# A change to a kernel

A Trainium2 kernel in raw Bass. Each change is traced through the code before it is run; then its result is given, and at the end why.

## The inputs

The reference program's inputs, by name, type and shape:

~~~text
x: float32 [8, 1024, 512]
ctx_1024: float32 [8, 1601, 512]
mask_SxS2_bk0: bool [1024, 1601]
g_xattn: float32 [1]
g_ffn: float32 [1]
L0_xattn_Wq: float32 [512, 512]
L0_xattn_bq: float32 [512]
L0_xattn_Wk: float32 [512, 512]
L0_xattn_bk: float32 [512]
L0_xattn_Wv: float32 [512, 512]
L0_xattn_bv: float32 [512]
L0_ffn_w_router: float32 [512]
L0_ffn_W1: float32 [512, 2048]
L0_ffn_b1: float32 [2048]
L0_ffn_W2: float32 [2048, 512]
L0_ffn_b2: float32 [512]
~~~

## The kernel

This version passes the check below. Parts that the changes do not touch are left out, as marked.

~~~python
from contextlib import ExitStack
import concourse.bass as bass
from concourse import mybir
F32 = mybir.dt.float32
F16 = mybir.dt.float16
U8 = mybir.dt.uint8
I32 = mybir.dt.int32
U32 = mybir.dt.uint32
ALU = mybir.AluOpType
ACT = mybir.ActivationFunctionType
AX = mybir.AxisListType
P = 128
BANK = 512
EPS = 1e-5
S_LN = 2.0 ** 2
S_A = 2.0 ** 4
S_W = 2.0 ** 8
S_Q = S_LN * S_A
S_CTX = 2.0 ** 4
S_P = 2.0 ** 12
S_OUT = 2.0 ** -2
S_G = 2.0 ** 6
# ... lines 23 to 32 left out
def share_banks(steps, banks, is_split):
    uses = {b: 0 for b in banks}
    splits = {b: 0 for b in banks}
    dealt = []
    for k, step in enumerate(steps):
        b = banks[k % len(banks)]
        uses[b] += 1
        splits[b] += is_split(step)
        dealt.append((step, b, uses[b], splits[b]))
    return {step: Bank(b, n, uses[b], m, splits[b]) for step, b, n, m in dealt}
def wait_apart(eng, sem, value, passed):
    eng.wait_ge(sem, value)
    eng.sem_inc(passed, 1)
def flamingo_gated_layer(nc, x, ctx_in, mask, g_xattn, g_ffn, Wq, bq, Wk, bk, Wv, bv, w_router, W1, b1, W2, b2, out):
    B, S, D = x.shape
    K = ctx_in.shape[1]
    F = W1.shape[1]
    TOP = S // 2
    DC = D // P
    QT = S // P
    HALF = S // 2
    KB = (K + P - 1) // P
    TAIL = KB - 1
# ... lines 56 to 63 left out
    K_EXP = 1.0 / (D ** 0.5) / (S_Q * S_CTX)
    h2_rows = nc.dram_tensor("h2_rows", [B * S, D], F32, kind="Internal").ap()
    slot_table = nc.dram_tensor("slot_table", [B * TOP, 2], F32, kind="Internal").ap()
    out_rows = out.rearrange("b s d -> (b s) d")
    with ExitStack() as whole:
# ... lines 69 to 84 left out
        tanh_f = keep("tanh_f", [P, 1], F32)
# ... lines 86 to 90 left out
        waits_passed = sem("waits_passed")
        with ExitStack() as part:
            def sb(name, shape, dt):
                return part.enter_context(nc.sbuf_tensor(name, shape, dt))
# ... lines 95 to 124 left out
            with nc.Block() as block:
# ... lines 126 to 142 left out
                def _(act):
                    with nc.allow_non_contiguous_dma(reason="a few hundred bias values, once"):
# ... lines 145 to 152 left out
                    nc.scalar.activation(tanh_f[:], gf_col[:], ACT.Tanh).then_inc(s_tanh, 1)
                    act.wait_ge(s_wv, 16)
                    nc.scalar.activation(wv_hi[:], wv_in[:], ACT.Copy, scale=S_W).then_inc(s_hi, 1)
                    for c in range(DC):
                        act.wait_ge(s_mm, c + 1)
                        nc.scalar.activation(a_hi[:, c, :], ps[c][:], ACT.Copy, scale=S_A).then_inc(s_hi, 1)
                    act.wait_ge(s_mm, DC + 2)
                    nc.scalar.activation(r_hi[:], ps[5][:, 0:DC], ACT.Copy, scale=S_W).then_inc(s_hi, 1)
                    act.wait_ge(s_mask, 16)
                    nc.scalar.activation(unseen[:], mask_in[:], ACT.Copy, scale=-1.0, bias=1.0).then_inc(s_hi, 1)
# ... lines 163 to 190 left out
                def _(dve):
# ... lines 192 to 200 left out
                    nc.vector.scalar_tensor_tensor(out=wv_lo[:], in0=wv_in[:], scalar=S_W, in1=wv_hi[:],
                                                   op0=ALU.mult, op1=ALU.subtract).then_inc(s_lo, 1)
                    for c in range(DC):
                        dve.wait_ge(s_hi, c + 2)
                        nc.vector.scalar_tensor_tensor(out=a_lo[:, c, :], in0=ps[c][:], scalar=S_A,
                                                       in1=a_hi[:, c, :], op0=ALU.mult,
                                                       op1=ALU.subtract).then_inc(s_lo, 1)
                    dve.wait_ge(s_mm, DC + 1)
                    nc.vector.tensor_scalar(q_bias[:], ps[4][:, 0:DC], S_Q, None, ALU.mult).then_inc(s_lo, 1)
                    dve.wait_ge(s_hi, DC + 2)
                    nc.vector.scalar_tensor_tensor(out=r_lo[:], in0=ps[5][:, 0:DC], scalar=S_W, in1=r_hi[:],
                                                   op0=ALU.mult, op1=ALU.subtract).then_inc(s_lo, 1)
                    dve.wait_ge(s_mm, DC + 3)
                    nc.vector.tensor_scalar(r_bias[:], ps[6][:, 0:1], S_Q * S_CTX, None,
                                            ALU.mult).then_inc(s_lo, 1)
                    dve.wait_ge(s_tanh, 2)
                    nc.vector.tensor_scalar(tanh_x[:], tanh_gx[:], 1.0 / (S_OUT * S_W), None,
                                            ALU.mult).then_inc(s_lo, 1)
                    nc.vector.tensor_scalar(bv_row[:], bv_in[:], tanh_gx[:], None, ALU.mult).then_inc(s_lo, 1)
# ... lines 220 to 223 left out
        with ExitStack() as part:
            def sb(name, shape, dt):
                return part.enter_context(nc.sbuf_tensor(name, shape, dt))
            def psem(name):
                return part.enter_context(nc.semaphore(name))
            x_in = [sb(f"x_in{s}", [P, D], F32) for s in range(2)]
            x_res = [sb(f"x_res{s}", [P, D], F32) for s in range(4)]
            h2 = [sb(f"h2_{s}", [P, D], F32) for s in range(2)]
            hT_hi = sb("hT_hi", [P, DC, S], F16)
            hT_lo = sb("hT_lo", [P, DC, S], F16)
            qT_hi = sb("qT_hi", [P, DC, S], F16)
            qT_lo = sb("qT_lo", [P, DC, S], F16)
            prob = [sb(f"prob{s}", [P, K], F32) for s in range(2)]
            pT_hi = sb("pT_hi", [P, KB, S], F16)
            pT_lo = sb("pT_lo", [P, KB, S], F16)
            c_in = [sb(f"c_in{s}", [P, D], F32) for s in range(4)]
            c_hi = sb("c_hi", [P, KB, D], F16)
            c_lo = sb("c_lo", [P, KB, D], F16)
            cT_hi = sb("cT_hi", [P, DC, K + 1], F16)
            cT_lo = sb("cT_lo", [P, DC, K + 1], F16)
# ... lines 244 to 252 stand in the diff
            rmax = [sb(f"rmax_{s}", [P, 1], F32) for s in range(2)]
            smax = [sb(f"smax_{s}", [P, 1], F32) for s in range(2)]
            shift = [sb(f"shift{s}", [P, 1], F32) for s in range(2)]
            rsum = [sb(f"rsum_{s}", [P, 1], F32) for s in range(2)]
            rinv = [sb(f"rinv_{s}", [P, 1], F32) for s in range(2)]
            o_scale = sb("o_scale", [P, QT], F32)
            junk = sb("junk", [P, D], F16)
            router8 = sb("router8", [P, QT], F32)
            full = [psem(f"bank_full{k}") for k in range(8)]
            hi_out = [psem(f"bank_hi_out{k}") for k in range(8)]
# ... lines 263 to 266 left out
            h2_stored = [psem(f"h2_stored{s}") for s in range(2)]
# ... lines 268 to 274 left out
            chunk_max = psem("chunk_max")
            row_max = psem("row_max")
            held_max = psem("held_max")
            shift_ready = psem("shift_ready")
            probs_ready = psem("probs_ready")
            row_sum = psem("row_sum")
            row_inv = psem("row_inv")
            scale_ready = psem("scale_ready")
            xbias_ready = psem("xbias_ready")
            ln2_stats = psem("ln2_stats")
# ... lines 285 to 290 stand in the diff
            r_kept = psem("router_kept")
            presets = psem("presets")
            def early_first():
                steps = [("stats", 0), ("stats", 1)]
                for t in range(QT):
# ... lines 296 to 302 stand in the diff
                    t = 4 * h
                    return ([("OT", h, 0)] + e * [("norm", t)] + [("OT", h, 1)]
# ... lines 305 to 311 stand in the diff
                        steps.append(("PT", t - 1))
                steps += e * [("stats", 0), ("stats", 1)]
                steps += contexts(0) + [("PT", QT - 1)] + e * [("norm", 3)] + [("O", 0)] + e * [("hT", 3)]
                for t in range(1, 4):
# ... lines 316 to 330 stand in the diff
                    if s[0] in ("S", "PT"):
                        out_ += [s + (c,) for c in range(NCH + 1)]
                    elif s[0] in ("Q", "R", "OT", "O"):
# ... lines 334 to 340 stand in the diff
                return b * QT + t + 1
            def is_drained(eng, step, b):
                g = at[step]
                eng.wait_ge(drained[g.index], g.use(b) + 1)
            def is_full(eng, step, b):
                g = at[step]
                eng.wait_ge(full[g.index], g.use(b))
            def is_free(eng, step, b):
                g = at[step]
                eng.wait_ge(drained[g.index], g.use(b))
# ... lines 351 to 369 left out
            def blocks_of(c):
                return range(c * CB, (c + 1) * CB) if c < NCH else range(TAIL, KB)
# ... lines 372 to 378 left out
            with nc.Block() as block:
                @block.sync
                def _(sp):
# ... lines 382 to 385 left out
                    def load_c(b, j, used):
                        rows = P if j < TAIL else TW
                        def slot_free():
                            if not isinstance(used, int) or used > 0:
                                sp.wait_ge(c_used[j % 4], used)
                        def load():
                            slot_free()
                            sp.dma_start(c_in[j % 4][0:rows, :], ctx_in[bass.ds(b, 1), j * P:j * P + rows, :]
                                         .rearrange("o p d -> p (o d)")).then_inc(c_loaded[j % 4], 16)
                        if j == TAIL:
                            load()
                        else:
                            with sp.If(seen[j // CB] > 0):
                                load()
                            with sp.Else():
                                slot_free()
                                sp.sem_inc(c_loaded[j % 4], 16)
                    def load_xres(b, t):
                        sp.wait_ge(y_stored[t % 4], 16 * (QT // 4 * b + t // 4 + 1))
                        sp.dma_start(x_res[t % 4][:], x[bass.ds(b, 1), t * P:(t + 1) * P, :]
                                     .rearrange("o p d -> p (o d)")).then_inc(xres_loaded[t % 4], 16)
                    def early_step(b, s):
# ... lines 408 to 416 stand in the diff
                        for j in range(4):
                            load_c(b, j, 0)
# ... lines 419 to 425 stand in the diff
                                load_x(b + 1, t)
                            for j in range(4):
                                load_c(b + 1, j, c_uses[j] * (b + 1))
# ... lines 429 to 435 stand in the diff
                                sp.wait_ge(h2_ready, turn(b, t))
                                sp.dma_start(h2_rows[bass.ds(b * S + t * P, P), :],
                                             h2[t % 2][:]).then_inc(h2_stored[t % 2], 16)
                                sp.wait_ge(y_ready, turn(b, t))
                                sp.dma_start(out_rows[bass.ds(b * S + t * P, P), :],
                                             x_res[t % 4][:]).then_inc(y_stored[t % 4], 16)
                                if t + 4 < QT:
                                    load_xres(b, t + 4)
                    over_batches(sp, early, main)
                    for s in range(4):
                        sp.wait_ge(y_stored[s], 16 * (QT // 4 * B + 1))
                    for s in range(2):
                        sp.wait_ge(h2_stored[s], 16 * (QT // 2 * B + 1))
                @block.gpsimd
                def _(pool):
# ... lines 451 to 453 left out
                    for s in range(4):
                        pool.sem_inc(y_stored[s], 16)
                    for s in range(2):
                        pool.sem_inc(h2_stored[s], 16)
                    def rstd(b, t, mv, rs, moments, eps_in, ready):
                        wait_apart(pool, moments, turn(b, t), waits_passed)
                        nc.gpsimd.tensor_scalar(rs[:], mv[:, 1:2], EPS, None, ALU.add).then_inc(eps_in, 1)
                        pool.wait_ge(eps_in, turn(b, t))
                        nc.gpsimd.tensor_tensor(rs[:], rs[:], minus_half[:], ALU.pow).then_inc(ready, 1)
                    def step(b, s):
                        if s[0] == "stats":
                            t = s[1]
                            rstd(b, t, mv1[t % 2], rs1[t % 2], ln1_moments, ln1_eps, ln1_rstd)
                    def early(b):
                        for s in early_first():
                            step(b, s)
                    def main(b, steps):
                        for s in steps:
                            if s[0] == "O":
                                t = s[1]
# ... lines 474 to 480 stand in the diff
                @block.tensor
                def _(pe):
                    seen = [pe.value_load(seen_flags[0:1, c:c + 1], min_val=0, max_val=1) for c in range(NCH + 1)]
                    def products(dst, pairs, start=True, stop=True):
                        n = 3 * len(pairs)
                        k = 0
                        for sh, sl, mh, ml in pairs:
                            for st, mo in ((sh, mh), (sh, ml), (sl, mh)):
                                last = pe.matmul(dst, st, mo, start=start and k == 0,
# ... lines 490 to 492 left out
                    def Q(b, s):
                        _, h, c = s
                        g = at[s]
                        is_drained(pe, ("hT", 4 * h + 3), b)
# ... lines 497 to 501 left out
                    def R(b, s):
# ... lines 503 to 517 left out
                    def pass_on(b, s, c):
                        is_free(pe, s + (c,), b)
                        pe.sem_inc(full[at[s + (c,)].index], 1)
                    def S_(b, s):
                        t = s[1]
                        if t == 0:
                            pe.wait_ge(c_used[TAIL % 4], c_uses[TAIL % 4] * (b + 1))
                        if t % 4 == 0:
                            is_drained(pe, ("Q", t // 4, DC - 1), b)
# ... lines 527 to 541 left out
                    def PT(b, s):
                        pe.wait_ge(probs_ready, turn(b, s[1]))
# ... lines 544 to 550 left out
                    def OT(b, s):
                        _, h, c = s
                        g = at[s]
                        if c == 0:
                            is_drained(pe, ("PT", 4 * h + 3, NCH), b)
# ... lines 556 to 568 left out
                    def O(b, s):
                        t = s[1]
                        g = at[s]
                        if t % 4 == 0:
                            is_drained(pe, ("OT", t // 4, DC - 1), b)
# ... lines 574 to 577 left out
                    def hT(b, s):
                        t = s[1]
                        g = at[s]
                        pe.wait_ge(h_ready, turn(b, t))
# ... lines 582 to 593 left out
                        return last
                    def ctx(b, s):
                        j = s[1]
                        g = at[s]
                        pe.wait_ge(c_loaded[j % 4], 16 * (c_uses[j % 4] * b + j // 4 + 1))
                        is_free(pe, s, b)
                        if j == TAIL:
                            ctx_turned(s).then_inc(full[g.index], 1)
                        else:
                            with pe.If(seen[j // CB] > 0):
# ... lines 604 to 611 stand in the diff
                                does_early[s[0]](b, s)
                    def main(b, steps):
                        for s in steps:
                            if s[0] in does:
                                does[s[0]](b, s)
                            elif s[0] in does_early:
                                does_early[s[0]](b + 1, s)
                    over_batches(pe, early, main)
                @block.scalar
                def _(act):
                    seen = [act.value_load(seen_flags[0:1, c:c + 1], min_val=0, max_val=1) for c in range(NCH + 1)]
                    act.wait_ge(presets, 4)
                    def Q(b, s):
# ... lines 625 to 627 left out
                        nc.scalar.activation(qT_hi[:, c, h * HALF:(h + 1) * HALF], ps[g.index][:], ACT.Identity,
                                             bias=q_bias[:, c:c + 1]).then_inc(hi_out[g.index], 1)
                    def S_(b, s):
                        t = s[1]
                        def exp(c):
                            act.wait_ge(shift_ready, turn(b, t))
                            return nc.scalar.activation(prob[t % 2][:, cols(c)], prob[t % 2][:, cols(c)], ACT.Exp,
                                                        bias=shift[t % 2][:], scale=K_EXP,
# ... lines 636 to 638 left out
                    def PT(b, s):
                        t = s[1]
                        q = slice(t * P, (t + 1) * P)
                        def taken(c):
                            g = at[s + (c,)]
                            is_full(act, s + (c,), b)
                            nc.scalar.activation(pT_hi[:, c * CB:(c + 1) * CB, q],
                                                 ps[g.index][:, 0:CW].rearrange("p (j q) -> p j q", j=CB),
                                                 ACT.Copy, scale=S_P).then_inc(hi_out[g.index], 1)
                        def passed(c):
                            is_full(act, s + (c,), b)
                            act.sem_inc(hi_out[at[s + (c,)].index], 1)
                        over_chunks(act, seen, taken, passed)
                        g = at[s + (NCH,)]
                        is_full(act, s + (NCH,), b)
                        nc.scalar.activation(pT_hi[0:TW, TAIL, q], ps[g.index][0:TW, 0:P],
                                             ACT.Copy, scale=S_P).then_inc(hi_out[g.index], 1)
                    def OT(b, s):
                        _, h, c = s
                        g = at[s]
# ... lines 659 to 664 stand in the diff
                        is_full(act, s, b)
                        nc.scalar.activation(hT_hi[:, :, t * P:(t + 1) * P],
                                             ps[g.index][:].rearrange("p (c q) -> p c q", c=DC),
                                             ACT.Copy, scale=S_LN).then_inc(hi_out[g.index], 1)
                    def ctx(b, s):
                        j = s[1]
                        g = at[s]
                        w = P if j < TAIL else TW
                        def arrived():
                            act.wait_ge(c_loaded[j % 4], 16 * (c_uses[j % 4] * b + j // 4 + 1))
                            is_full(act, s, b)
                        def split():
                            arrived()
                            nc.scalar.activation(cT_hi[:, :, j * P:j * P + w],
                                                 ps[g.index][:].rearrange("p (c k) -> p c k", c=DC)[:, :, 0:w],
                                                 ACT.Copy, scale=S_CTX)
                            nc.scalar.activation(c_hi[0:w, j, :], c_in[j % 4][0:w, :], ACT.Copy,
                                                 scale=S_CTX).then_inc(hi_out[g.index], 1)
                        if j == TAIL:
                            split()
                        else:
                            with act.If(seen[j // CB] > 0):
                                split()
# ... lines 688 to 695 stand in the diff
                                does_early[s[0]](b, s)
                    def main(b, steps):
                        for k, s in enumerate(steps):
                            if s[0] == "S" and steps[k + 1][0] == "PT":
                                PT(b, steps[k + 1])
                                S_(b, s)
                            elif s[0] == "PT" and steps[k - 1][0] == "S":
                                continue
                            elif s[0] in does:
                                does[s[0]](b, s)
                            elif s[0] in does_early:
                                does_early[s[0]](b + 1, s)
                    over_batches(act, early, main)
                @block.vector
                def _(dve):
# ... lines 711 to 716 stand in the diff
                                                              op0=ALU.mult, op1=ALU.subtract)
                    def Q(b, s):
                        _, h, c = s
                        g = at[s]
                        q = slice(h * HALF, (h + 1) * HALF)
                        hi_is_out(dve, s, b)
                        nc.vector.scalar_tensor_tensor(out=qT_lo[:, c, q], in0=ps[g.index][:],
                                                       scalar=q_bias[:, c:c + 1], in1=qT_hi[:, c, q], op0=ALU.add,
                                                       op1=ALU.subtract).then_inc(drained[g.index], 1)
                    def R(b, s):
                        g = at[s]
                        is_full(dve, s, b)
                        nc.vector.tensor_scalar(r_all[:], ps[g.index][:, 0:QT], S_A * S_CTX / S_W, r_bias[:],
                                                ALU.mult, ALU.add).then_inc(drained[g.index], 1)
                    def S_(b, s):
                        t = s[1]
                        def masked(c, w):
                            g = at[s + (c,)]
                            return nc.vector.scalar_tensor_tensor(
                                out=prob[t % 2][:, cols(c)], in0=unseen[:, t, cols(c)], scalar=MASKED,
                                in1=ps[g.index][:, 0:w], op0=ALU.mult, op1=ALU.add)
# ... lines 738 to 745 left out
                        def passed(c):
                            is_full(dve, s + (c,), b)
                            dve.sem_inc(drained[at[s + (c,)].index], 1)
# ... lines 749 to 752 left out
                        dve.wait_ge(chunk_max, turn(b, t))
                        nc.vector.tensor_reduce(rmax[t % 2][:], cmax[t % 2][:], AX.X, ALU.max).then_inc(row_max, 1)
                        dve.wait_ge(row_max, turn(b, t))
                        if t == 0:
                            is_drained(dve, ("R",), b)
                        nc.vector.tensor_scalar(smax[t % 2][:], rmax[t % 2][:], FLOOR, r_all[:, t:t + 1], ALU.max,
                                                ALU.add).then_inc(held_max, 1)
                        dve.wait_ge(held_max, turn(b, t))
                        nc.vector.tensor_scalar(shift[t % 2][:], smax[t % 2][:], r_all[:, t:t + 1], -K_EXP, ALU.subtract,
                                                ALU.mult).then_inc(shift_ready, 1)
                    def PT(b, s):
# ... lines 764 to 771 left out
                        def passed(c):
                            hi_is_out(dve, s + (c,), b)
                            dve.sem_inc(drained[at[s + (c,)].index], 1)
# ... lines 775 to 779 left out
                        nc.vector.tensor_reduce(rsum[t % 2][:], csum[t % 2][:], AX.X, ALU.add).then_inc(row_sum, 1)
                        dve.wait_ge(row_sum, turn(b, t))
                        nc.vector.reciprocal(rinv[t % 2][:], rsum[t % 2][:]).then_inc(row_inv, 1)
                        dve.wait_ge(row_inv, turn(b, t))
                        nc.vector.tensor_scalar(o_scale[:, t:t + 1], rinv[t % 2][:], tanh_x[:], None,
                                                ALU.mult).then_inc(scale_ready, 1)
                    def OT(b, s):
# ... lines 787 to 790 left out
                        lo_half(qT_lo[:, c, q], ps[g.index][:], S_OUT / (S_P * S_CTX),
                                qT_hi[:, c, q]).then_inc(drained[g.index], 1)
                    def O(b, s):
                        t = s[1]
                        g = at[s]
                        xr = x_res[t % 4]
                        is_full(dve, s, b)
                        dve.wait_ge(xbias_ready, turn(b, t))
                        dve.wait_ge(scale_ready, turn(b, t))
                        nc.vector.scalar_tensor_tensor(out=xr[:], in0=ps[g.index][:], scalar=o_scale[:, t:t + 1],
# ... lines 801 to 826 stand in the diff
                        dve.wait_ge(x_loaded[t % 2], 16 * (QT // 2 * b + t // 2 + 1))
                        nc.vector.bn_stats(st1[t % 2][:], x_in[t % 2][:]).then_inc(ln1_stats, 1)
                        wait_apart(dve, ln1_stats, turn(b, t), waits_passed)
                        nc.vector.bn_aggr(mv1[t % 2][:], st1[t % 2][:]).then_inc(ln1_moments, 1)
                    def norm(b, s):
                        t = s[1]
                        dve.wait_ge(ln1_rstd, turn(b, t))
                        nc.vector.tensor_scalar(x_in[t % 2][:], x_in[t % 2][:], mv1[t % 2][:, 0:1], rs1[t % 2][:],
                                                ALU.subtract, ALU.mult).then_inc(h_ready, 1)
                    def hT(b, s):
# ... lines 837 to 842 left out
                    def ctx(b, s):
# ... lines 844 to 846 left out
                        def arrived():
                            dve.wait_ge(c_loaded[j % 4], 16 * (c_uses[j % 4] * b + j // 4 + 1))
# ... lines 849 to 852 left out
                                    ps[g.index][:].rearrange("p (c k) -> p c k", c=DC)[:, :, 0:w], S_CTX,
                                    cT_hi[:, :, j * P:j * P + w]).then_inc(drained[g.index], 1)
                            lo_half(c_lo[0:w, j, :], c_in[j % 4][0:w, :], S_CTX,
                                    c_hi[0:w, j, :]).then_inc(c_used[j % 4], 1)
                        if j == TAIL:
                            split()
                        else:
                            with dve.If(seen[j // CB] > 0):
                                split()
                            with dve.Else():
# ... lines 863 to 870 stand in the diff
                    def main(b, steps):
                        for s in steps:
                            if s[0] in does:
                                does[s[0]](b, s)
                            else:
                                does_early[s[0]](b + 1, s)
                    over_batches(dve, early, main)
        with ExitStack() as part:
            def sb(name, shape, dt):
                return part.enter_context(nc.sbuf_tensor(name, shape, dt))
            def psem(name):
                return part.enter_context(nc.semaphore(name))
# ... lines 883 to 901 left out
            r_line = sb("r_line", [P, S], F32)
            cmp_junk = [sb(f"cmp_junk{s}", [P, S + P], F16) for s in range(2)]
# ... lines 904 to 948 left out
            def ffn_steps(prepare):
                steps = [("selT", s) for s in range(ST)]
                extra = {}
                if prepare:
                    extra = {1: [("line", 0), ("line", 1)], FT - 4: [("pick",)]}
                    for t in range(QT):
                        extra.setdefault(2 + t, []).append(("rank", t))
                    extra[1 + QT] = extra[1 + QT] + [("slots",)]
                for f in range(FT + 2):
                    if f < FT:
                        steps.append(("up", f))
                    if f == 0:
                        steps.append(("now",))
                    if f >= 2:
                        steps.append(("down", f - 2))
                    steps += extra.get(f, [])
                return steps + [("upd", s) for s in range(ST)]
            at = share_banks([s for s in ffn_steps(False) if s[0] in ("selT", "up")], [0, 1, 2],
                             lambda s: s[0] == "selT")
            at.update(share_banks([("line", 0), ("line", 1)], [7], lambda s: False))
            at.update({("upd", s): Bank(3 + s, 1, 1, 0, 0) for s in range(ST)})
# ... lines 970 to 985 left out
            with nc.Block() as block:
                @block.sync
                def _(sp):
                    sp.dma_start(b2_row[:], b2.partition_broadcast(P)).then_inc(small_loaded, 16)
                    with nc.allow_non_contiguous_dma(reason="two thousand bias values, once"):
# ... lines 991 to 1007 left out
                def _(pool):
# ... lines 1009 to 1017 left out
                    pool.sem_inc(adds_done, 1)
                    def fill_table(b):
                        wait_apart(pool, entry_ready, b + 1, waits_passed)
                        wait_apart(pool, slots_ready, b + 1, waits_passed)
# ... lines 1022 to 1025 left out
                    def gather(b):
                        wait_apart(pool, rows_ready, b + 1, waits_passed)
                        for s in range(ST):
                            pool.indirect_dma_start(sel[s][:], None, h2_rows,
                                                    bass.IndirectOffsetOnAxis(ap=row_next[:, s:s + 1], axis=0),
                                                    bounds_check=B * S - 1,
                                                    oob_is_err=True).then_inc(gathered, 16)
                    def main(b, steps):
                        for s in steps:
# ... lines 1035 to 1038 left out
                            if s[0] == "upd":
                                k = s[1]
                                wait_apart(pool, upd_ready, ST * b + k + 1, waits_passed)
                                pool.indirect_dma_start(out_rows,
                                                        bass.IndirectOffsetOnAxis(ap=row_now[:, k:k + 1], axis=0),
                                                        upd[k][:], None, bounds_check=B * S - 1, oob_is_err=True,
                                                        compute_op=ALU.add).then_inc(upd_added, 16)
                        pool.wait_ge(upd_added, 16 * ST * (b + 1))
                        pool.sem_inc(adds_done, 1)
# ... lines 1048 to 1110 left out
                def _(act):
                    nc.scalar.activation(e_neg[:], router[:], ACT.Exp, scale=-1.0).then_inc(sig_step, 1)
                    for n in range(NW):
                        act.wait_ge(w_loaded[n % NSLOT], 16 * (n // NSLOT + 1))
                        dst = w1_hi[:, n % DC, (n // DC) * D:(n // DC + 1) * D] if n < NW1 else w2_hi[:, n - NW1, :]
                        nc.scalar.activation(dst, w_in[n % NSLOT][:], ACT.Copy, scale=S_W).then_inc(w_hi_done, 1)
                    act.wait_ge(small_loaded, 32)
                    def main(b, steps):
                        for s in steps:
                            if s[0] == "selT":
                                g = at[s]
                                is_full(act, s, b)
                                nc.scalar.activation(selT_hi[:, :, s[1] * P:(s[1] + 1) * P],
                                                     ps[g.index][:].rearrange("p (c q) -> p c q", c=DC),
                                                     ACT.Copy, scale=S_LN).then_inc(hi_out[g.index], 1)
                            if s[0] == "up":
# ... lines 1127 to 1130 left out
                                nc.scalar.activation(act_f[f % 2][:], ps[g.index][:], ACT.Gelu_apprx_tanh,
                                                     bias=b1_col[:, f:f + 1],
                                                     scale=1.0 / (S_LN * S_W)).then_inc(drained[g.index], 1)
                                is_drained(act, s, b)
                                nc.scalar.activation(act_hi[f % 3][:], act_f[f % 2][:], ACT.Copy,
                                                     scale=S_G).then_inc(act_hi_done, 1)
                    over_batches(act, main)
                @block.vector
                def _(dve):
                    for k in range(8):
                        dve.sem_inc(drained[k], 1)
                    dve.sem_inc(act_ready, 2)
                    def take_scores(b):
# ... lines 1144 to 1146 left out
                        nc.vector.tensor_scalar(entry[:, :, 0], tok_iota[:], row_base[:], None,
                                                ALU.add)
                        nc.vector.tensor_copy(entry[:, :, 1], weight[:, bass.ds(b * QT, QT)]).then_inc(entry_ready, 1)
                        nc.vector.tensor_scalar(row_base[:], row_base[:], float(S), None, ALU.add).then_inc(bases, 1)
# ... lines 1151 to 1156 left out
                    def rank_tile(b, s):
# ... lines 1158 to 1162 left out
                        if t > 0:
                            nc.vector.tensor_scalar(junk[:, 0:t * P], r_line[:, 0:t * P], me, None, ALU.is_ge,
                                                    ALU.add, accum_out=counts[:, t, 0:1])
                        nc.vector.tensor_scalar(junk[:, t * P:S], r_line[:, t * P:S], me, None, ALU.is_gt,
                                                ALU.add, accum_out=counts[:, t, 1:2])
                        nc.vector.scalar_tensor_tensor(out=junk[:, S:S + P], in0=r_line[:, t * P:(t + 1) * P],
                                                       scalar=me, in1=below[:], op0=ALU.is_equal, op1=ALU.mult,
                                                       accum_out=counts[:, t, 2:3]).then_inc(counted, 1)
                    def slots(b):
                        dve.wait_ge(counted, QT * (b + 1))
                        nc.vector.tensor_reduce(rank[:], counts[:], AX.X, ALU.add).then_inc(ranked, 1)
                        dve.wait_ge(ranked, b + 1)
                        nc.vector.tensor_scalar(far[:], rank[:], float(TOP), FAR, ALU.is_ge,
                                                ALU.mult).then_inc(far_ready, 1)
                        dve.wait_ge(far_ready, b + 1)
                        nc.vector.scalar_tensor_tensor(out=slot_f[:], in0=rank[:], scalar=slot_base[:], in1=far[:],
                                                       op0=ALU.add, op1=ALU.add).then_inc(slotf_ready, 1)
                        dve.wait_ge(slotf_ready, b + 1)
                        nc.vector.tensor_copy(slot[:], slot_f[:]).then_inc(slots_ready, 1)
                        nc.vector.tensor_scalar(slot_base[:], slot_base[:], float(TOP), None,
                                                ALU.add).then_inc(bases, 1)
# ... lines 1184 to 1189 left out
                    nc.vector.tensor_scalar(e_one[:], e_neg[:], 1.0, None, ALU.add).then_inc(sig_step, 1)
# ... lines 1191 to 1193 left out
                    nc.vector.tensor_scalar(weight[:], sig[:], tanh_f[:], None, ALU.mult).then_inc(weight_ready, 1)
# ... lines 1195 to 1198 left out
                    for n in range(NW):
# ... lines 1200 to 1209 left out
                        nc.vector.scalar_tensor_tensor(out=lo, in0=w_in[n % NSLOT][:], scalar=S_W, in1=hi, op0=ALU.mult,
                                                       op1=ALU.subtract).then_inc(w_lo_done, 1)
                    pick(0)
                    dve.wait_ge(small_loaded, 32)
                    def main(b, steps):
                        for s in steps:
                            if s[0] == "selT":
# ... lines 1217 to 1219 left out
                                nc.vector.scalar_tensor_tensor(
                                    out=selT_lo[:, :, q], in0=ps[g.index][:].rearrange("p (c q) -> p c q", c=DC),
                                    scalar=S_LN, in1=selT_hi[:, :, q], op0=ALU.mult,
                                    op1=ALU.subtract).then_inc(drained[g.index], 1)
# ... lines 1224 to 1229 left out
                            elif s[0] == "up":
                                f = s[1]
                                dve.wait_ge(act_hi_done, FT * b + f + 1)
                                nc.vector.scalar_tensor_tensor(out=act_lo[f % 3][:], in0=act_f[f % 2][:], scalar=S_G,
                                                               in1=act_hi[f % 3][:], op0=ALU.mult,
                                                               op1=ALU.subtract).then_inc(act_ready, 1)
# ... lines 1236 to 1243 left out
                            elif s[0] == "upd":
# ... lines 1245 to 1247 left out
                                nc.vector.scalar_tensor_tensor(out=upd[k][:], in0=ps[g.index][:],
                                                               scalar=1.0 / (S_G * S_W), in1=b2_row[:], op0=ALU.mult,
                                                               op1=ALU.add).then_inc(drained[g.index], 1)
                                is_drained(dve, s, b)
                                nc.vector.tensor_scalar(upd[k][:], upd[k][:], weight_now[:, k:k + 1], None,
                                                        ALU.mult).then_inc(upd_ready, 1)
# ... lines 1254 to 1258 left out
def kernel(**inputs):
# ... lines 1260 to 1265 left out
    for name in _INS:
        a = _np.ascontiguousarray(inputs[name])
        arrays[f"in_{name}_dram"] = a
        args.append(nc.dram_tensor(f"in_{name}_dram", a.shape, _mybir.dt.from_np(a.dtype), kind="ExternalInput").ap())
    for i, (shape, dtype) in enumerate(_OUTS):
        dt = _mybir.dt.from_np(_np.dtype(dtype))
        args.append(nc.dram_tensor(f"out_{i}_dram", shape, dt, kind="ExternalOutput").ap())
# ... lines 1273 to 1275 left out
~~~

## The check

Each version is built for the chip and then run in the instruction-level simulator with its race detector on. The run must end, and the outputs must be finite and agree with the reference within bounds. A version can fail by a data race, a semaphore race, a deadlock, NaN or inf, wrong values, a read of memory that it has not written, or a refusal by the build. The simulator fills memory that was never written with NaN and refuses most reads of bytes that still belong to an earlier tile.

## Change 1, to the kernel above

~~~diff
--- before.py
+++ after.py
@@ -244,9 +244,12 @@
             st1 = [sb(f"st1_{s}", [P, 6], F32) for s in range(2)]
             mv1 = [sb(f"mv1_{s}", [P, 2], F32) for s in range(2)]
             rs1 = [sb(f"rs1_{s}", [P, 1], F32) for s in range(2)]
-            st2 = [sb(f"st2_{s}", [P, 6], F32) for s in range(2)]
-            mv2 = [sb(f"mv2_{s}", [P, 2], F32) for s in range(2)]
-            rs2 = [sb(f"rs2_{s}", [P, 1], F32) for s in range(2)]
+            st2 = [sb(f"st2_{s}", [P, 6], F32) for s in range(4)]
+            mv2 = [sb(f"mv2_{s}", [P, 2], F32) for s in range(4)]
+            rs2 = [sb(f"rs2_{s}", [P, 1], F32) for s in range(4)]
+            shift2 = [sb(f"shift2_{s}", [P, 1], F32) for s in range(4)]
+            y_mul = [sb(f"y_mul{s}", [P, 1], F32) for s in range(4)]
+            y_add = [sb(f"y_add{s}", [P, 1], F32) for s in range(4)]
             r_all = sb("r_all", [P, QT], F32)
             cmax = [sb(f"cmax{s}", [P, NCH + 1], F32) for s in range(2)]
             csum = [sb(f"csum{s}", [P, NCH + 1], F32) for s in range(2)]
@@ -285,6 +288,8 @@
             ln2_moments = psem("ln2_moments")
             ln2_eps = psem("ln2_eps")
             ln2_rstd = psem("ln2_rstd")
+            ln2_shift = psem("ln2_shift")
+            y_affine = psem("y_affine")
             h2_ready = psem("h2_ready")
             y_ready = psem("y_ready")
             r_done = psem("router_tile_done")
@@ -296,7 +301,7 @@
                     steps += [("norm", t), ("hT", t)]
                     if t + 2 < QT:
                         steps.append(("stats", t + 2))
-                return steps + [("ctx", j) for j in range(KB)]
+                return steps
             def main_steps(prepare):
                 e = prepare
                 def contexts(h):
@@ -305,7 +310,13 @@
                             + e * [("hT", t), ("norm", t + 1)] + [("OT", h, 2)]
                             + e * [("stats", t + 2), ("hT", t + 1)] + [("OT", h, 3)]
                             + e * [("norm", t + 2), ("stats", t + 3), ("hT", t + 2)])
-                steps = [("Q", h, c) for h in range(2) for c in range(DC)] + [("R",)]
+                steps, left = [], KB
+                for k in range(2 * DC):
+                    steps.append(("Q", k // DC, k % DC))
+                    n = -(-left // (2 * DC - k))
+                    steps += [("ctx", j) for j in range(KB - left, KB - left + n)]
+                    left -= n
+                steps.append(("R",))
                 for t in range(QT):
                     steps.append(("S", t))
                     if t > 0:
@@ -316,15 +327,11 @@
                     steps += [("O", t), ("Y", t - 1)] + e * (t > 1) * [("stats", t + 2)]
                 steps += contexts(1)
                 steps += e * [("norm", 7)] + [("Y", 3)] + e * [("hT", 7)]
-                blocks = list(range(KB)) if e else []
                 for t in range(4, QT):
-                    steps += [("ctx", j) for j in blocks[:3]]
-                    blocks = blocks[3:]
                     steps.append(("O", t))
                     if t > 4:
                         steps.append(("Y", t - 1))
-                steps += [("ctx", j) for j in blocks] + [("Y", QT - 1)]
-                return steps
+                return steps + [("Y", QT - 1)]
             def groups_main():
                 out_ = []
                 for s in main_steps(False):
@@ -334,7 +341,7 @@
                         out_.append(s)
                 return out_
             at = share_banks(groups_main(), [0, 1, 2, 3, 4, 5], lambda s: s[0] in ("Q", "PT", "OT"))
-            at.update(share_banks([s for s in early_first() if s[0] in ("hT", "ctx")], [6, 7],
+            at.update(share_banks([s for s in early_first() if s[0] == "hT"] + [("ctx", j) for j in range(KB)], [6, 7],
                                   lambda s: True))
             c_uses = [len(range(s, KB, 4)) for s in range(4)]
             def turn(b, t):
@@ -408,9 +415,6 @@
                         if s[0] == "hT" and s[1] + 2 < QT:
                             is_drained(sp, s, b)
                             load_x(b, s[1] + 2)
-                        if s[0] == "ctx" and s[1] + 4 < KB:
-                            j = s[1]
-                            load_c(b, j + 4, c_uses[j % 4] * b + j // 4 + 1)
                     def early(b):
                         for t in range(2):
                             load_x(b, t)
@@ -419,7 +423,9 @@
                         for s in early_first():
                             early_step(b, s)
                     def main(b, steps):
-                        prepare = ("ctx", 0) in steps
+                        prepare = ("hT", 0) in steps
+                        for j in range(4, KB):
+                            load_c(b, j, c_uses[j % 4] * b + j // 4)
                         if prepare:
                             is_full(sp, ("Q", 0, 0), b)
                             for t in range(2):
@@ -429,7 +435,7 @@
                         for t in range(4):
                             load_xres(b, t)
                         for s in steps:
-                            if s[0] in ("hT", "ctx"):
+                            if s[0] == "hT":
                                 early_step(b + 1, s)
                             if s[0] == "Y":
                                 t = s[1]
@@ -474,7 +480,15 @@
                                 pool.wait_ge(xres_loaded[t % 4], 16 * (QT // 4 * b + t // 4 + 1))
                                 nc.gpsimd.tensor_tensor(x_res[t % 4][:], x_res[t % 4][:], bv_row[:],
                                                         ALU.add).then_inc(xbias_ready, 1)
-                                rstd(b, t, mv2[t % 2], rs2[t % 2], ln2_moments, ln2_eps, ln2_rstd)
+                                rstd(b, t, mv2[t % 4], rs2[t % 4], ln2_moments, ln2_eps, ln2_rstd)
+                                wait_apart(pool, ln2_rstd, turn(b, t), waits_passed)
+                                nc.gpsimd.tensor_scalar(shift2[t % 4][:], mv2[t % 4][:, 0:1], rs2[t % 4][:], -1.0,
+                                                        ALU.mult, ALU.mult).then_inc(ln2_shift, 1)
+                                nc.gpsimd.tensor_scalar(y_mul[t % 4][:], rs2[t % 4][:], tanh_f[:], 1.0, ALU.mult,
+                                                        ALU.add)
+                                wait_apart(pool, ln2_shift, turn(b, t), waits_passed)
+                                nc.gpsimd.tensor_scalar(y_add[t % 4][:], shift2[t % 4][:], tanh_f[:], None,
+                                                        ALU.mult).then_inc(y_affine, 1)
                             else:
                                 step(b + 1, s)
                     over_batches(pool, early, main)
@@ -604,8 +618,8 @@
                                 ctx_turned(s).then_inc(full[g.index], 1)
                             with pe.Else():
                                 pe.sem_inc(full[g.index], 1)
-                    does = {"Q": Q, "R": R, "S": S_, "PT": PT, "OT": OT, "O": O}
-                    does_early = {"hT": hT, "ctx": ctx}
+                    does = {"Q": Q, "R": R, "S": S_, "PT": PT, "OT": OT, "O": O, "ctx": ctx}
+                    does_early = {"hT": hT}
                     def early(b):
                         for s in early_first():
                             if s[0] in does_early:
@@ -659,6 +673,17 @@
                         is_full(act, s, b)
                         nc.scalar.activation(qT_hi[:, c, h * HALF:(h + 1) * HALF], ps[g.index][:], ACT.Copy,
                                              scale=S_OUT / (S_P * S_CTX)).then_inc(hi_out[g.index], 1)
+                    def Y(b, s):
+                        t = s[1]
+                        xr = x_res[t % 4]
+                        act.wait_ge(y_affine, turn(b, t))
+                        act.wait_ge(h2_stored[t % 2], 16 * (QT // 2 * b + t // 2 + 1))
+                        act.wait_ge(r_done, turn(b, t))
+                        nc.scalar.activation(h2[t % 2][:], xr[:], ACT.Identity, bias=shift2[t % 4][:],
+                                             scale=rs2[t % 4][:]).then_inc(h2_ready, 1)
+                        act.wait_ge(h2_ready, turn(b, t))
+                        nc.scalar.activation(xr[:], xr[:], ACT.Identity, bias=y_add[t % 4][:],
+                                             scale=y_mul[t % 4][:]).then_inc(y_ready, 1)
                     def hT(b, s):
                         t = s[1]
                         g = at[s]
@@ -688,8 +713,8 @@
                             with act.Else():
                                 arrived()
                                 act.sem_inc(hi_out[g.index], 1)
-                    does = {"Q": Q, "S": S_, "PT": PT, "OT": OT}
-                    does_early = {"hT": hT, "ctx": ctx}
+                    does = {"Q": Q, "S": S_, "PT": PT, "OT": OT, "Y": Y, "ctx": ctx}
+                    does_early = {"hT": hT}
                     def early(b):
                         for s in early_first():
                             if s[0] in does_early:
@@ -711,6 +736,7 @@
                     seen = [dve.value_load(seen_flags[0:1, c:c + 1], min_val=0, max_val=1) for c in range(NCH + 1)]
                     for k in range(8):
                         dve.sem_inc(drained[k], 1)
+                    dve.sem_inc(r_done, 2)
                     dve.wait_ge(presets, 4)
                     def lo_half(dst, src, scale, hi):
                         return nc.vector.scalar_tensor_tensor(out=dst, in0=src, scalar=scale, in1=hi,
@@ -801,26 +827,19 @@
                                                        in1=xr[:], op0=ALU.mult,
                                                        op1=ALU.add).then_inc(drained[g.index], 1)
                         is_drained(dve, s, b)
-                        nc.vector.bn_stats(st2[t % 2][:], xr[:]).then_inc(ln2_stats, 1)
+                        nc.vector.bn_stats(st2[t % 4][:], xr[:]).then_inc(ln2_stats, 1)
                         wait_apart(dve, ln2_stats, turn(b, t), waits_passed)
-                        nc.vector.bn_aggr(mv2[t % 2][:], st2[t % 2][:]).then_inc(ln2_moments, 1)
+                        nc.vector.bn_aggr(mv2[t % 4][:], st2[t % 4][:]).then_inc(ln2_moments, 1)
                     def Y(b, s):
                         t = s[1]
-                        xr = x_res[t % 4]
-                        dve.wait_ge(ln2_rstd, turn(b, t))
-                        dve.wait_ge(h2_stored[t % 2], 16 * (QT // 2 * b + t // 2 + 1))
-                        nc.vector.tensor_scalar(h2[t % 2][:], xr[:], mv2[t % 2][:, 0:1], rs2[t % 2][:],
-                                                ALU.subtract, ALU.mult).then_inc(h2_ready, 1)
                         dve.wait_ge(h2_ready, turn(b, t))
-                        nc.vector.scalar_tensor_tensor(out=xr[:], in0=h2[t % 2][:], scalar=tanh_f[:], in1=xr[:],
-                                                       op0=ALU.mult, op1=ALU.add).then_inc(y_ready, 1)
                         if t > 0:
-                            dve.wait_ge(r_done, turn(b, t - 1))
+                            dve.wait_ge(r_done, turn(b, t - 1) + 2)
                         nc.vector.scalar_tensor_tensor(out=junk[:], in0=h2[t % 2][:], scalar=1.0, in1=router_row[:],
                                                        op0=ALU.mult, op1=ALU.mult,
                                                        accum_out=router8[:, t:t + 1]).then_inc(r_done, 1)
                         if t == QT - 1:
-                            dve.wait_ge(r_done, turn(b, t))
+                            dve.wait_ge(r_done, turn(b, t) + 2)
                             nc.vector.tensor_copy(router[:, bass.ds(b * QT, QT)], router8[:]).then_inc(r_kept, 1)
                     def stats(b, s):
                         t = s[1]
@@ -863,8 +882,8 @@
                                 arrived()
                                 dve.sem_inc(drained[g.index], 1)
                                 dve.sem_inc(c_used[j % 4], 1)
-                    does = {"Q": Q, "R": R, "S": S_, "PT": PT, "OT": OT, "O": O, "Y": Y}
-                    does_early = {"stats": stats, "norm": norm, "hT": hT, "ctx": ctx}
+                    does = {"Q": Q, "R": R, "S": S_, "PT": PT, "OT": OT, "O": O, "Y": Y, "ctx": ctx}
+                    does_early = {"stats": stats, "norm": norm, "hT": hT}
                     def early(b):
                         for s in early_first():
                             does_early[s[0]](b, s)
~~~

### Trace

1. The diff, hunk by hunk.
- SBUF: st2, mv2 and rs2 go from 2 to 4 slots; new `shift2`, `y_mul`, `y_add`, each [P,1] with 4 slots.
- Semaphores: new `ln2_shift`, `y_affine`.
- `early_first()` drops the ctx steps; `main_steps` places ctx(j) after the Q steps and drops them from the end.
- `at`: banks 6 and 7 are dealt hT, then ctx 0..KB-1.
- sync: c_in reloads for j>=4 move to the head of `main`; `prepare` tests ("hT", 0).
- gpsimd: four-slot mv2/rs2 and three new tensor_scalars.
- tensor, scalar, vector: ctx moves to `does` with index b.
- scalar: new `Y` writes h2 and x_res.
- vector: `r_done` is preset by 2; Y keeps only the router product and, at the last tile, the copy into `router`.

2. Ctx placement. With n = ceil(left/(8-k)) over k = 0..7, the last trip has divisor 1 and takes all that is left, so each j in 0..KB-1 appears once, in order. For KB=9, n is 2,1,1,1,1,1,1,1. Every S comes later. `groups_main` picks only S, PT and the Q/R/OT/O names, so ctx claims none of banks 0 to 5.

3. Do banks 6 and 7 keep their dealt order? In time they see hT(0,0..7), ctx(0,all), hT(1,0..7), ctx(1,all). The first hT of the next batch sits in `contexts(0)`, after all Q steps. `at` deals hT 0..7 then ctx 0..KB-1 per batch, so `g.use(b)` counts match. The last batch runs `main_steps(False)`, which still has its ctx steps, and `does` gives them b rather than b+1. Counts agree.

4. c_in loads. Early issues j=0..3. Main(b) issues j=4 with wait `c_uses[0]*b + 1`, meaning ctx(b,0) is used; j=8 waits for `c_uses[0]*b + 2`, ctx(b,4). The next batch's j=0..3 wait for `c_uses[j] * (b + 1)`, all uses of the slot. Could sync stall the others? These waits depend on ctx(b) on PE, ACT and DVE, none of which needs x_res or the next x. load_c(b,0..3) was issued in main(b-1) or early. No cycle there. One load at a time is in flight per c_loaded semaphore, since the next waits for c_used, which needs the previous load.

5. Can ctx(b+1) overwrite cT or c_hi while PE still reads batch b? ACT writes cT_hi only after `is_full(act, s, b)`, whose increment rides on PE transposes issued after every S and OT of the earlier batch. The Trainium skill (TensorE page) states that matmuls start and complete in program order, so the old reads are over. DVE writes cT_lo and c_lo after hi_out. Reading: PE's S at t=0 waits `c_used[TAIL % 4]` for `c_uses[TAIL % 4] * (b + 1)`, incremented by the tail's final lo_half, which follows all earlier ones on DVE's FIFO queue. That wait remains and now follows ctx in PE's list. R's body is mostly left out; nothing printed ties it to a block written too late.

6. Pool chain for tile t. rstd increments ln2_rstd; `wait_apart(pool, ln2_rstd, turn(b, t)...)` precedes the reads of rs2. shift2 = mean*rs*(-1) increments ln2_shift, which is awaited before y_add reads shift2. y_mul = rs*tanh_f + 1 has no increment of its own. Does ACT see it? ACT waits y_affine from the y_add instruction behind it; each Q7 core works its queue in FIFO order, and completion needs all eight cores' writes landed, so y_mul is written. All operands are SBUF fp32, legal for GpSimd. tanh_f is written by ACT in the first block and kept in `whole`; the block has ended by then.

7. Reuse of the four slots. DVE at O(4) rewrites mv2[0]; its pool readers of tile 0 precede y_affine(0), then h2_ready(0), which DVE awaited in Y(0), ahead of O(4) in the list. Pool at O(4) rewrites rs2[0], shift2[0], y_mul[0], y_add[0]. ACT's last reader is the second activation, y_ready(0). Pool first waits xres_loaded[0] for tile 4; that load waits y_stored[0] >= 32, whose store followed y_ready(0). For batch 1, tile 0 with QT=8: y_stored[0] >= 48, the preset plus tiles 0 and 4. Closed by `pool.wait_ge(xres_loaded...)`.

8. x_res. DVE's O write and bn_stats read finish before ln2_moments, because DVE waits drained and then ln2_stats; pool passes this on through y_affine. ACT then reads xr, waits its own h2_ready, and rewrites xr in place. Sync stores after y_ready. Ordered throughout.

9. h2 and r_done. After router products 0..n-1, r_done is n+2. ACT's `act.wait_ge(r_done, turn(b, t))`: t=0 needs 1, t=1 needs 2, both met by the preset; t=2 needs 3, product 0 done, the very reader of h2[0]; t=7 needs 8, product 5. In batch 1, t=0 needs 9, product 6. The DMA reader is covered by h2_stored. DVE waits `turn(b, t - 1) + 2`: at t=1 that is 3, correct; at t=7 the copy needs 10, all eight. The preset is DVE's own early sequencer increment, and later products increment behind it, so no foreign increment can meet a wait.

10. Deadlock between DVE Y and ACT Y? DVE Y(t) needs ACT Y(t), which needs pool O(t), DVE Y(t-2) and the h2 store of t-2, all earlier in every list. ACT's only reordering is PT before S, and no Y lies between such a pair. The Y order is 0,1,2,3,4..7. Sync handles Y in the same order, and tile t+4's x_res load comes after tile t's y_ready. Pool's O(t) needs that load, and O(4) follows Y(0) everywhere. No cycle.

11. Values. h2 = x*rs - mean*rs is the former (x-mean)*rs. y = x*(1+g*rs) - g*mean*rs equals x + g*h2. ACT computes func(scale*in+bias) with [P,1] pointer scale and bias, allowed by the skill's ScalarE page; in fp32 only rounding changes. A near tie in the top-half selection could move, a small risk.

12. Forecast: no fault found. The riskiest access is ACT's write to h2[t % 2] beside DVE's router read, closed by `act.wait_ge(r_done, turn(b, t))` with the preset of 2; next is the unsignalled y_mul, closed by y_affine. Left-out lines and rounding in the selection keep some doubt.

Verdict before the run: it passes the check (chance of passing: 86 in 100).

### Result

The version passed the check.

## Why change 1 passed

A near version failed with a data race:

~~~text
RaceCondition: Single-core race (core 0)
WRITE(y_mul0) without proper synchronization with prior op READ(y_mul0) which is Activation instruction #81, but this WRITE is only synchronized with Activation instructions through #80.
Prior Instruction I-7512 : ACT Activation wait:S[h2_ready]>=R[Activation_tmp_6671] out=[dt.float32@x_res0_set:[[512, 128], [1, 512]]] in=[dt.float32@x_res0_set:[[512, 128], [1, 512]], dt.float32@y_add0_set:[[1, 128], [1, 1]], dt.float32@y_mul0_set:[[1, 128], [1, 1]], 0] func=ActivationFunctionType.Identity  update:S[y_ready]++1
[cut]
~~~

From that version to this one (the hunks that bear on the fault; one other is left out):

~~~diff
--- before.py
+++ after.py
@@ -245,10 +245,10 @@
             mv1 = [sb(f"mv1_{s}", [P, 2], F32) for s in range(2)]
             rs1 = [sb(f"rs1_{s}", [P, 1], F32) for s in range(2)]
-            st2 = [sb(f"st2_{s}", [P, 6], F32) for s in range(2)]
-            mv2 = [sb(f"mv2_{s}", [P, 2], F32) for s in range(2)]
-            rs2 = [sb(f"rs2_{s}", [P, 1], F32) for s in range(2)]
-            shift2 = [sb(f"shift2_{s}", [P, 1], F32) for s in range(2)]
-            y_mul = [sb(f"y_mul{s}", [P, 1], F32) for s in range(2)]
-            y_add = [sb(f"y_add{s}", [P, 1], F32) for s in range(2)]
+            st2 = [sb(f"st2_{s}", [P, 6], F32) for s in range(4)]
+            mv2 = [sb(f"mv2_{s}", [P, 2], F32) for s in range(4)]
+            rs2 = [sb(f"rs2_{s}", [P, 1], F32) for s in range(4)]
+            shift2 = [sb(f"shift2_{s}", [P, 1], F32) for s in range(4)]
+            y_mul = [sb(f"y_mul{s}", [P, 1], F32) for s in range(4)]
+            y_add = [sb(f"y_add{s}", [P, 1], F32) for s in range(4)]
             r_all = sb("r_all", [P, QT], F32)
             cmax = [sb(f"cmax{s}", [P, NCH + 1], F32) for s in range(2)]
@@ -481,12 +481,12 @@
                                 nc.gpsimd.tensor_tensor(x_res[t % 4][:], x_res[t % 4][:], bv_row[:],
                                                         ALU.add).then_inc(xbias_ready, 1)
-                                rstd(b, t, mv2[t % 2], rs2[t % 2], ln2_moments, ln2_eps, ln2_rstd)
+                                rstd(b, t, mv2[t % 4], rs2[t % 4], ln2_moments, ln2_eps, ln2_rstd)
                                 wait_apart(pool, ln2_rstd, turn(b, t), waits_passed)
-                                nc.gpsimd.tensor_scalar(shift2[t % 2][:], mv2[t % 2][:, 0:1], rs2[t % 2][:], -1.0,
+                                nc.gpsimd.tensor_scalar(shift2[t % 4][:], mv2[t % 4][:, 0:1], rs2[t % 4][:], -1.0,
                                                         ALU.mult, ALU.mult).then_inc(ln2_shift, 1)
-                                nc.gpsimd.tensor_scalar(y_mul[t % 2][:], rs2[t % 2][:], tanh_f[:], 1.0, ALU.mult,
+                                nc.gpsimd.tensor_scalar(y_mul[t % 4][:], rs2[t % 4][:], tanh_f[:], 1.0, ALU.mult,
                                                         ALU.add)
                                 wait_apart(pool, ln2_shift, turn(b, t), waits_passed)
-                                nc.gpsimd.tensor_scalar(y_add[t % 2][:], shift2[t % 2][:], tanh_f[:], None,
+                                nc.gpsimd.tensor_scalar(y_add[t % 4][:], shift2[t % 4][:], tanh_f[:], None,
                                                         ALU.mult).then_inc(y_affine, 1)
                             else:
@@ -680,9 +680,9 @@
                         act.wait_ge(h2_stored[t % 2], 16 * (QT // 2 * b + t // 2 + 1))
                         act.wait_ge(r_done, turn(b, t))
-                        nc.scalar.activation(h2[t % 2][:], xr[:], ACT.Identity, bias=shift2[t % 2][:],
-                                             scale=rs2[t % 2][:]).then_inc(h2_ready, 1)
+                        nc.scalar.activation(h2[t % 2][:], xr[:], ACT.Identity, bias=shift2[t % 4][:],
+                                             scale=rs2[t % 4][:]).then_inc(h2_ready, 1)
                         act.wait_ge(h2_ready, turn(b, t))
-                        nc.scalar.activation(xr[:], xr[:], ACT.Identity, bias=y_add[t % 2][:],
-                                             scale=y_mul[t % 2][:]).then_inc(y_ready, 1)
+                        nc.scalar.activation(xr[:], xr[:], ACT.Identity, bias=y_add[t % 4][:],
+                                             scale=y_mul[t % 4][:]).then_inc(y_ready, 1)
                     def hT(b, s):
                         t = s[1]
~~~

The place most easily broken is Pool's rewrite of `y_mul[t % 4]` after ACT has read it. ACT's `Y` reads it in its second activation, the one with `.then_inc(y_ready, 1)`. In this version the slot returns four tiles later. Before tile 4's writes, Pool passes `pool.wait_ge(xres_loaded[t % 4], ...)`. That load follows `sp.wait_ge(y_stored[t % 4], ...)` at 32, and tile 0's store follows `y_ready`. So the read is over.

The near version used `t % 2`. Slot 0 then returned at tile 2, where the wait covers `xres_loaded[2]` and says nothing of tile 0's `y_ready`. The chain Pool did have ran through DVE's `ln2_moments` for tile 2. DVE had earlier waited for tile 0's `h2_ready`, which ends only ACT's first activation. The message fits: the `WRITE(y_mul0)` is synchronized through Activation #80, while the reader is #81, which waits for `h2_ready` and updates `y_ready`. It does not name the writing tile.

The rule comes from the code and the message: an increment on one instruction does not cover a later reader on the same engine. Matching the parameter slots to the four `x_res` slots lets the store-and-reload chain guard them.

The trace in hindsight. The forecast was right. Step 7 decided it: it follows `y_mul[0]` from the `y_ready` activation through the store and `xres_loaded[0]`, with values 32 for tile 4 and 48 for batch 1, tile 0; both recount correctly. Step 12 put the `h2[t % 2]` write first, whereas the near run failed on reuse of `y_mul0`, the slot that step 7 had closed. Step 5 noted the left-out body of `R`. Step 2 used KB=9 as a sample size; steps 3 and 7 used this kernel's QT=8. The result settles the doubt about rounding in the top-half selection for the tested inputs, and the doubt about left-out lines in the simulator; no chip run is shown.

To carry over. When per-tile scalars are computed on one engine and read by two instructions of another, check that the slot's next write is ordered after the last reader's increment, not the first's. Compare the slot count with that of the buffer whose reload wait carries that order.
